# A change to a kernel

A Trainium2 kernel in raw Bass. Each change is traced through the code before it is run; then its result is given, and at the end why.

## The inputs

From the reference program:

~~~python
kernel_name = 'mk_decoder_postln_d2_seqx_r4_266c80'
~~~

The reference program's inputs, by name, type and shape:

~~~text
x: float32 [16, 128, 256]
ctx_1024: float32 [16, 128, 256]
L0_attn_q: float32 [256]
L0_attn_k: float32 [256]
L0_attn_log_decay: float32 [16]
L0_attn_norm_weight: float32 [256]
L0_attn_o_w: float32 [256, 256]
L0_xattn_Wq: float32 [256, 256]
L0_xattn_bq: float32 [256]
L0_xattn_Wk: float32 [256, 256]
L0_xattn_bk: float32 [256]
L0_xattn_Wv: float32 [256, 256]
L0_xattn_bv: float32 [256]
L0_xattn_Wo: float32 [256, 256]
L0_xattn_bo: float32 [256]
L0_ffn_w_gate: float32 [704, 256]
L0_ffn_w_up: float32 [704, 256]
L0_ffn_w_down: float32 [256, 704]
L1_attn_gamma1: float32 [256]
L1_attn_beta1: float32 [256]
L1_attn_wq: float32 [256, 16, 16]
L1_attn_wk: float32 [256, 16, 16]
L1_attn_wv: float32 [256, 16, 16]
L1_attn_wo: float32 [16, 16, 256]
L1_attn_w1: float32 [256, 1024]
L1_attn_b1: float32 [1024]
L1_attn_w2: float32 [1024, 256]
L1_attn_b2: float32 [256]
L1_xattn_Wq: float32 [256, 256]
L1_xattn_bq: float32 [256]
L1_xattn_Wk: float32 [256, 256]
L1_xattn_bk: float32 [256]
L1_xattn_Wv: float32 [256, 256]
L1_xattn_bv: float32 [256]
L1_xattn_Wo: float32 [256, 256]
L1_xattn_bo: float32 [256]
L1_ffn_gate_w: float32 [256, 8]
L1_ffn_gate_b: float32 [8]
L1_ffn_w1: float32 [8, 256, 512]
L1_ffn_b1: float32 [8, 512]
L1_ffn_w2: float32 [8, 512, 256]
L1_ffn_b2: float32 [8, 256]
~~~

## The kernel

This version passes the check below. Parts that the changes do not touch are left out, as marked.

~~~python
from contextlib import ExitStack
import numpy as np
import concourse.bass as bass
from concourse import mybir
ALU = mybir.AluOpType
ACT = mybir.ActivationFunctionType
AX = mybir.AxisListType
F32 = mybir.dt.float32
U32 = mybir.dt.uint32
P = 128
B = 16
D = 256
H = 16
DH = D // H
NS = 6
HC = P // DH
F0 = 704
F0C = 6
FH = F0 // 2
F1 = 1024
F1C = F1 // P
E = 8
EH = 512
EHC = EH // P
UP = 2 * EH + EHC
EW_N = UP + EHC * D
# ... lines 27 to 33 left out
HR = 32
# ... lines 35 to 38 left out
XW = D + 1
BATCHES = [range(0, 8), range(8, 16)]
REGION = [len(b) * P for b in BATCHES]
TILES = [2 * len(b) + E - 1 for b in BATCHES]
TILE_OF = [(b, j) for b in range(len(BATCHES)) for j in range(TILES[b])]
NT = len(TILE_OF)
# ... lines 45 to 49 left out
         ("q1", 2 * D), ("kv1", 4 * D), ("wo1", 2 * D), ("w1", 2 * F1), ("w2", F1C * D),
         ("q2", 2 * D), ("kv2", 4 * D), ("o2", 2 * D), ("gate", 2 * E)]
# ... lines 52 to 58 stand in the diff
    for name, n in table:
        out[name] = (at, at + n)
# ... lines 61 to 63 left out
    def __init__(self, at, prior, full, out, also=0):
        self.at, self.prior, self.full, self.out, self.also = at, prior, full, out, also
# ... lines 66 to 87 left out
    at = [j for j, step in enumerate(steps) if step == name][i]
# ... lines 89 to 92 left out
    def wait_ge(self, sem, value):
        if value > self.passed.get(sem.name, 0):
            self.passed[sem.name] = value
            self.e.wait_ge(sem, value)
# ... lines 97 to 102 left out
def piece(pe=0.0, fills=(), work=(), needs=(), alone=False):
    return pe, fills, work, needs, alone
def plan_attention(n, a, rope):
    K, V, Q = (n, "xT", a), (n, "kv", a), (n, "q", a)
    load = a and n + NS < B
# ... lines 108 to 110 left out
        yield piece(work=[("d", 0.42, None), ("P", 0.95, None)], needs=[V])
        yield piece(work=[("D", 0.84, None), ("P", 0.95, None)])
        yield piece(work=[("D", 0.42, None)])
# ... lines 114 to 123 left out
    yield piece(work=[*[("s", 0.5, None)] * load, ("D", 0.41, (n, "done", a))])
def plan_sample(n):
    y, gu, w1 = (n, "y"), [(n, "gu", j) for j in range(2)], [(n, "w1", j) for j in range(2)]
    yield piece(work=[("D", 0.72, None), ("A", 0.7, None)], needs=[(n, "x")], alone=n < NS)
    yield piece(1.31, [y], [("D", 0.15, None), ("p", 0.57, (n, "root")), ("A", 0.37, y)])
    yield piece(work=[("D", 1.34, None), ("P", 0.57, None)], needs=[(n, "root")])
    yield piece(work=[("D", 0.41, None)])
    yield from plan_attention(n, 0, True)
    yield piece(work=[("D", 1.6, None), ("A", 0.42, None)])
    yield piece(work=[("D", 1.33, None)])
# ... lines 134 to 136 left out
    yield piece(work=[("A", 0.47, None), ("D", 1.07, None), ("p", 0.79, (n, "hq"))], needs=[(n, "h")], alone=True)
    yield piece(work=[("D", 0.42, gu[1]), ("D", 1.95, None)], needs=[(n, "silu")])
    yield piece(work=[("A", 0.47, None), ("D", 1.07, None), ("P", 0.79, None)])
    yield piece(0.66, [(n, "hqT")], [("A", 0.9, (n, "hqT"))], [(n, "hq")])
    yield piece(2.9, [(n, "dn")], [("D", 0.41, (n, "dn")), ("D", 0.87, None), ("P", 0.57, None)], ["wdn"])
    yield piece(work=[("D", 1.27, None), ("P", 0.66, None)])
    yield piece(work=[("D", 0.41, None)])
# ... lines 144 to 149 left out
    yield piece(work=[("p", 0.72, (n, "twice")), ("D", 0.41, None)])
    load = n + NS < B
# ... lines 152 to 155 left out
    yield piece(work=[("D", 1.3, None), ("P", 0.57, None)], needs=[(n, "twice")])
    yield piece(work=[("D", 0.41, None)])
# ... lines 158 to 161 left out
def plan_weights():
    for i in range(9):
        yield piece(work=[("D", 2.25, None), ("A", 0.63, ("abs", i))], needs=[("w4", i // 4), *[("wq", i - 2)] * (i > 1)],
                    alone=True)
        yield piece(work=[("D", 1.4, None), ("P", 1.2, ("wq", i)) if i % 2 else ("D", 0.7, ("wq", i))],
                    needs=[("abs", i)])
# ... lines 168 to 175 left out
    yield piece(work=[("S", 0.5, "wdn")])
def batch_of(n):
    return next(b for b, samples in enumerate(BATCHES) if n in samples)
def plan_fold():
    for a in range(2):
        yield piece(work=[("A", 0.5, ("spread", a))], needs=[("w", a), *[("F", "bo", 0)] * a], alone=True)
        yield piece(0.9, [("F", "bo", a)], [("D", 0.41, ("F", "bo", a))])
def plan_router():
    for n in range(B):
# ... lines 185 to 211 stand in the diff
        for at in range(lo, lo + TILES[b] + 2):
            if at < lo + TILES[b]:
                yield "turn", at
                yield from after.get(("rows", at), [])
            if lo < at <= lo + TILES[b]:
                yield "up", at - 1
                yield from after.get(("load up", at - 1), [])
            if at >= lo + 2:
# ... lines 220 to 238 stand in the diff
            before = HOME["store"][x][1]
# ... lines 240 to 250 stand in the diff
        yield from (("fetch", n) for n in samples)
        for n in samples:
            yield "join", n
            if n > samples[0]:
                yield "finish", n - 1
        yield "finish", samples[-1]
# ... lines 257 to 269 stand in the diff
        self.part, self.at, self.engine, self.before, self.needs = part, at, engine, before, needs
        self.fills, self.steps, self.end = fills, [], None
def works_of(part, pieces):
    chain, out = None, []
    for at, (pe, fills, work, needs, alone) in enumerate(pieces):
        chain, new = None if alone else chain, True
        for engine, us, name in [("PE", pe, None)] * (pe > 0) + list(work):
            if not (out and out[-1].at == at and out[-1].engine == engine):
                out.append(Work(part, at, engine.upper(), chain, list(needs) if new or alone else [],
                                fills if engine == "PE" else ()))
            out[-1].steps.append((us, name))
            if engine.isupper():
                chain, new = out[-1], False
# ... lines 283 to 296 stand in the diff
        left, at, out = list(empty), now, []
        for name in names:
            if name[1] in PAIRS:
                b = min(range(7), key=lambda b: (max(left[b:b + 2]), b % 2))
# ... lines 301 to 308 left out
            out.append((b, n))
        return at, out
# ... lines 311 to 318 stand in the diff
                if x.before is not None:
                    ready = max(ready, x.before.end + (2 * HOP if x.before.engine == "PE" else HOP))
                at, spots = ready if engine == "L" else max(ready, free.get(engine, 0.0)), []
                if x.fills:
                    at, spots = places(x.fills, at)
                rank = (round(at, 3), p == len(parts) - 1, ready)
# ... lines 325 to 328 left out
        rank, x, at, spots = best
# ... lines 330 to 332 left out
        for us, name in x.steps:
            at += us
            if name is not None:
                there[name] = at
# ... lines 337 to 339 left out
        for name in x.fills:
            there["f", *name] = at + HOP
# ... lines 342 to 353 stand in the diff
    R, nR = spans(ROWS)
    C, nC = spans(COLS)
    T, nT = spans(CONST)
# ... lines 357 to 363 stand in the diff
            return ctx.enter_context(nc.sbuf_tensor(name, [P, *shape], dtype))
        def sem(name):
            return ctx.enter_context(nc.semaphore(name))
        def sems(name, n=NS):
            return [sem(f"{name}{i}") for i in range(n)]
# ... lines 369 to 377 left out
        k_ = lambda name: cst[:, T[name][0]:T[name][1]]
        ident = k_("ident")
        mask8 = k_("mask8")
# ... lines 381 to 385 left out
        XA, Z, AT, XT, XB = (slot_rows[:, :, i, :] for i in range(5))
        XT = XT.rearrange("p s (c k) -> p s c k", c=2)
        Y = sb("Y", NS, D)
        cT = sb("cT", NS, 2, P)
        VS = sb("VS", NS, VP)
        PT_all = sb("PT", NS * PTW)
        KB_all = sb("KB", NS * 1024)
        PT = [PT_all[:, s * PTW:(s + 1) * PTW] for s in range(NS)]
        KB = [KB_all[:, s * 1024:(s + 1) * 1024] for s in range(NS)]
        stat = sb("stat", NS, 9)
        sm = sb("sm", NS, 2, 3, 24)
        X6 = sb("X6", NS, XW)
# ... lines 398 to 400 left out
        EW = [sb(f"EW{i}", EW_N) for i in range(2)]
        work = sb("work", 2 * XW + 4 * D + 2 * EHC * P)
        at = 0
        XS, XST, YB, HM = [], [], [], []
        for buffers, width in ((XS, XW), (XST, D), (YB, D), (HM, EHC * P)):
            for i in range(2):
# ... lines 407 to 413 stand in the diff
        gm = sb("gm", 2)
        mx8 = sb("mx8", B, 8)
        ix8 = sb("ix8", 8, dtype=U32)
# ... lines 417 to 422 left out
        idx = sb("idx", B, 2, dtype=U32)
        base = sb("base", len(BATCHES), E)
        cnt = sb("cnt", 2, E)
        below = sb("below", NTMAX, E)
        tcol = sb("tcol", 3, NTMAX)
        tab = [sb(f"tab{b}", 2, TILES[b], dtype=U32) for b in range(len(BATCHES))]
# ... lines 429 to 441 stand in the diff
        vector, scalar, gpsimd = sems("vector"), sems("scalar"), sems("gpsimd")
        wxn_ready, wabs_ready, wy_ready, wq_even, wq_odd = (sem(n) for n in (
            "wxn_ready", "wabs_ready", "wy_ready", "wq_even", "wq_odd"))
# ... lines 445 to 451 stand in the diff
            return ap.rearrange("p (a b) -> p a b", b=n)
        def bc(ap, *shape):
            return ap.to_broadcast([ap.shape[0], *shape])
        def slot(n):
            return n % NS
# ... lines 457 to 463 stand in the diff
            return PT[s][:, 0:D], PT[s][:, D:2 * D]
        def fp4_h(s, j):
# ... lines 466 to 488 left out
        raw = [(EW[0][:, 0:F0C * D], F0C * D), (EW[1][:, 0:F0C * D], F0C * D), (work[:, 0:2 * F0], 2 * F0)]
        wq_tmp = [(v[:, 0:512], v[:, 512:1024]) for v in (work[:, 2 * F0:2 * F0 + 1024], spare[:, 0:1024])]
        ws = spare[:, 1024:1024 + 192].rearrange("p (a b c) -> p a b c", a=2, b=3)
        wq_parts = [(i, lo, min(512, n - lo)) for i, (_, n) in enumerate(raw) for lo in range(0, n, 512)]
        def wq_part(i, width):
            return tuple(v[:, 0:width] for v in wq_tmp[i % 2])
# ... lines 495 to 502 stand in the diff
                return KB_all[:, 3 * D * j:3 * D * (j + 1)]
# ... lines 504 to 510 stand in the diff
                k.wait_ge(emptied[b], n)
        def mm(k, o, pairs):
            for i, (a, b) in enumerate(pairs):
                last = k.e.matmul(o, a, b, start=(i == 0), stop=(i == len(pairs) - 1))
            return last
        def pe_transpose(k, u, src, n=2):
            for c in range(n):
                last = k.e.transpose(ps[:, u.at, c * P:(c + 1) * P], src[:, c * P:(c + 1) * P], ident)
            last.then_inc(filled[u.at], 1)
        def pe_scores(k, pair, lhsT, rhs, rows_):
            for c in range(NC):
                for n in range(NR):
                    lane, at = slice(n * HR, n * HR + rows_), pair[n // 2].at + n % 2
                    last = k.e.matmul(ps[:, at, c * P:(c + 1) * P], lhsT[lane, c * P:(c + 1) * P],
                                      rhs[lane, c * P:(c + 1) * P], start=True, stop=True)
                    if c == NC - 1:
                        last.then_inc(filled[at], 1)
        def pe_attention(k, n, a, X, rope):
# ... lines 529 to 536 left out
            k.wait_ge(ld_c[s], 16 * (turn(n) + 1))
# ... lines 538 to 549 left out
            for name, made, src in (("kT", "kv", rowsK(s)), ("qT", "q", rowsQ(s))):
# ... lines 551 to 556 left out
                k.wait_ge(memsets, 4 + NS)
# ... lines 558 to 581 left out
            for i in range(H):
# ... lines 583 to 586 left out
                last = k.e.matmul(ps[lane:lane + HR, u.at, c:c + P], VS[:, s, h * (DH + 1):h * (DH + 1) + HR],
                                  exps(s, a, i // HC)[:, i % HC * P:(i % HC + 1) * P], start=True, stop=True)
            last.then_inc(filled[u.at], 1)
# ... lines 590 to 611 left out
        def pe_sample(k, n):
# ... lines 613 to 633 left out
            for j in range(2):
# ... lines 635 to 641 left out
                last.then_inc(filled[u.at], 1)
# ... lines 643 to 652 left out
            last.then_inc(filled[u.at], 1)
# ... lines 654 to 673 left out
            last.then_inc(filled[u.at], 1)
# ... lines 675 to 682 left out
            for c in range(2):
                last = k.e.matmul(o[:, c, :], AT[:, s, c * P:(c + 1) * P], V1(s)[:, c, :], start=True, stop=True)
            last.then_inc(filled[u.at], 1)
# ... lines 686 to 691 left out
            for c in range(2):
                last = k.e.matmul(o[:, c, :], qpT(s)[:, c, :], S1(s)[:, c, :], start=True, stop=True)
            last.then_inc(filled[u.at], 1)
# ... lines 695 to 709 left out
            for m in range(2):
# ... lines 711 to 713 left out
                for j in range(4):
                    lo = (4 * m + j) * P
                    last = mm(k, ps[:, u.at, j * P:(j + 1) * P], [(w1[:, c, lo:lo + P], XT[:, s, c, :])
                                                                 for c in range(2)])
                last.then_inc(filled[u.at], 1)
# ... lines 719 to 729 left out
        def pe_weights(k):
# ... lines 731 to 733 left out
            for i in range(2):
                rows6 = v3(raw[i][0], D)
                for c in range(2):
                    for j in range(2):
# ... lines 738 to 741 left out
                        for m in range(3 * j, 3 * j + 3):
                            last = k.e.transpose(ps[:, u.at, (m - 3 * j) * P:(m - 3 * j) * P + kw[m]],
                                                 rows6[0:kw[m], m, c * P:(c + 1) * P], ident[0:kw[m], 0:kw[m]])
                        last.then_inc(filled[u.at], 1)
                    yield
            rows2 = v3(raw[2][0], F0)
            for m in range(F0C):
# ... lines 749 to 752 left out
                for i in range(2):
                    last = k.e.transpose(ps[0:kw[m], u.at, i * P:(i + 1) * P], rows2[:, i, m * P:m * P + kw[m]], ident)
                last.then_inc(filled[u.at], 1)
# ... lines 756 to 758 left out
        def pe_fold(k):
            for a in range(2):
                u, wo = F["bo", a], v3(w("o" + "02"[a]), D)
                yield
                claim(k, u)
                k.wait_ge(spread, 2 * a + 2)
                k.wait_ge(ld_w[1 + a], 16)
                mm(k, ps[:, u.at, 0:D], [(bv_all[:, c, :], wo[:, c, :]) for c in range(2)]).then_inc(filled[u.at], 1)
                yield
        def pe_router(k):
            wg3 = v3(w("gate"), E)
            for n in range(B):
# ... lines 771 to 782 left out
                u = u_["rank"]
                claim(k, u)
                k.wait_ge(picked, 2 * n + 1)
# ... lines 786 to 792 stand in the diff
        def pe_bias(k):
            for n in range(B):
                u = U[n]["gT"]
                claim(k, u)
                k.wait_ge(picked, 2 * n + 2)
                k.e.transpose(ps[0:E, u.at, 0:P], gates[:, n % 2, :], ident).then_inc(filled[u.at], 1)
                yield
                u, y = U[n]["b2"], U[n]["gT"]
                claim(k, u)
                k.wait_ge(emptied[y.at], y.out)
                k.wait_ge(ld_b2, 16)
                k.e.matmul(ps[:, u.at, 0:D], gT[0:E, :], b2m[0:E, :], start=True, stop=True).then_inc(filled[u.at], 1)
                yield
        def pe_tiles(k):
            for what, x in tile_turns():
                if what == "turn":
                    u, (i, y, uses) = M["xT", x], HOME["rows"][x]
                    claim(k, u)
                    k.wait_ge(ld_xs[i], 16 * uses)
                    pe_transpose(k, u, XS[i])
                elif what == "up":
# ... lines 814 to 817 left out
                    k.wait_ge(ld_up[i], 16 * uses)
                    for c4 in range(EHC):
                        last = mm(k, ps[:, u.at, c4 * P:(c4 + 1) * P],
                                  [(w1[:, c, c4 * P:(c4 + 1) * P], xT[:, c, :]) for c in range(2)])
                    last.then_inc(filled[u.at], 1)
                elif what == "down":
# ... lines 824 to 827 left out
                    k.wait_ge(ld_down[i], 16 * uses)
# ... lines 829 to 831 left out
        def pe_start(k):
# ... lines 833 to 835 left out
            k.e.matmul(ps[:, u.at, 0:2], k_("block"), par[:, 0:2], start=True, stop=True).then_inc(filled[u.at], 1)
# ... lines 837 to 843 left out
        def dve_norm(k, n, ln, src, dst):
            s = slot(n)
            v = stat[:, s, :]
            k.wait_ge(gpsimd[s], count(GPSIMD, n, "root", ln))
# ... lines 848 to 864 left out
        def dve_attention(k, n, a, X, rope, xout):
# ... lines 866 to 869 left out
            k.wait_ge(memsets, 4 + NS)
# ... lines 871 to 918 left out
            if a and turn(n):
                k.wait_ge(saved[s], 16 * turn(n))
            dve_norm(k, n, (1, 6)[a], Z[:, s, :], xout)
            yield
        def dve_sample(k, n):
            e, s, u_ = k.e, slot(n), U[n]
            for c in range(2):
                k.wait_ge(ld_xT[s], 16 * (turn(n) + 1))
# ... lines 927 to 936 left out
            k.wait_ge(ld_x[s], 16 * (turn(n) + 1))
# ... lines 938 to 990 left out
            e.tensor_tensor(S1(s)[:, :, 0:P], o[:, :, 0:P], bc(k_("block").unsqueeze(1), 2, P), ALU.mult)
# ... lines 992 to 998 left out
            e.tensor_tensor(AT[:, s, :].rearrange("p (c h d) -> p c h d", c=2, h=HC),
                            o[:, :, 0:P].rearrange("p c (h d) -> p c h d", h=HC),
                            bc(inv.unsqueeze(3), 2, HC, DH), ALU.mult).then_inc(emptied[u.at], 1)
# ... lines 1002 to 1016 left out
            e.tensor_tensor(Z[:, s, :], ps[:, u.at, 0:D], r("b2"), ALU.add).then_inc(emptied[u.at], 1)
# ... lines 1018 to 1026 left out
        def dve_weights(k):
            for i, (f, lo, width) in enumerate(wq_parts):
                part, tmp, small = raw[f][0][:, lo:lo + width], wq_part(i, width), lambda j: ws[:, i % 2, j, :]
                k.wait_ge((*ld_gu, ld_dn)[f], 16)
                if i >= 2:
                    k.wait_ge(wq_odd if i % 2 else wq_even, i // 2)
                dve_fp4_head(k, part, width, tmp, small, wxn_ready)
                yield
                k.wait_ge(wabs_ready, i + 1)
                if i % 2:
                    dve_fp4_tail(k, tmp).then_inc(wy_ready, 1)
                else:
                    k.after(k.step(dve_fp4_tail(k, tmp)))
                    dve_fp4_scale(k, part, width, tmp, small).then_inc(wq_even, 1)
                yield
            for piece in range(4 + F0C // 2 + 1):
                yield
        def dve_fold(k):
            for a in range(2):
                u, bo = F["bo", a], r("bo" + "02"[a])
                yield
                k.wait_ge(filled[u.at], u.full)
                k.wait_ge(ld_row, 16)
                k.e.tensor_tensor(bo, bo, ps[:, u.at, 0:D], ALU.add).then_inc(emptied[u.at], 1)
                yield
        def dve_router(k):
            e = k.e
            for n in range(B):
# ... lines 1055 to 1077 left out
                e.tensor_copy(X6[:, slot(n), D:XW], k_("dest")[:, 2 * n:2 * n + 1])
# ... lines 1079 to 1081 left out
                run = k_(f"region{b}") if n == BATCHES[b][0] else base[:, b, :]
                placed = k.step(e.tensor_tensor(lg[:, :], ps[:, u.at, 0:E], run, ALU.add))
                e.tensor_tensor(base[:, b, :], ps[:, u.at, E:2 * E], run, ALU.add).then_inc(emptied[u.at], 1)
                k.after(placed)
                k.after(k.step(e.tensor_tensor(pos[:, :, :], sel[:, :, :], bc(lg[:, :].unsqueeze(1), 2, E), ALU.mult)))
                k.after(k.step(e.tensor_reduce(posf[:, :], pos[:, :, :], AX.X, ALU.add)))
# ... lines 1088 to 1094 stand in the diff
        def dve_table(k, b):
            e, nt, last = k.e, TILES[b], BATCHES[b][-1]
            c, end, region = cnt[:, 0, :], cnt[:, 1, :], k_(f"region{b}")
            hit, tiles = below[0:1, 0:nt, :], k_("tiles")[0:1, 0:nt]
            owner, gone, rows_ = (tcol[0:1, i, 0:nt] for i in range(3))
            u = U[last]["rank"]
# ... lines 1101 to 1116 left out
        def dve_bias(k):
            for n in range(B):
# ... lines 1119 to 1125 stand in the diff
        def dve_join(k):
            e = k.e
            for what, n in join_turns():
                v, rows_ = mv2[:, n, :], join_rows(n)
                x6 = rows_[:, 2 * D:3 * D]
                if what == "join":
                    k.wait_ge(fetched[n], 16)
                    for i in range(2):
                        e.scalar_tensor_tensor(out=x6, in0=rows_[:, i * D:(i + 1) * D], scalar=mx8[:, n, i:i + 1], in1=x6,
                                               op0=ALU.mult, op1=ALU.add).then_inc(joined, 1)
                        k.wait_ge(joined, 2 * n + i + 1)
                    dve_stats(k, v, x6, 1e-5).then_inc(var6, 1)
                elif what == "finish":
                    k.wait_ge(root6, n + 1)
                    e.tensor_scalar(x6, x6, v[:, 6:7], v[:, 7:8], ALU.subtract, ALU.mult).then_inc(out_ready, 1)
                yield
        def dve_tiles(k):
            for what, x in tile_turns():
# ... lines 1144 to 1153 stand in the diff
            e, u, oT = k.e, start_fill, v3(w("oT"), D)
            k.wait_ge(lam_exp, 1)
# ... lines 1156 to 1172 left out
        def act_attention(k, n, a, rope):
# ... lines 1174 to 1189 left out
            e.activation(KT(s), ps[:, u.at, :], ACT.Identity, scale=k_("kkeep"),
                         bias=k_("kminus")).then_inc(emptied[u.at], 1)
# ... lines 1192 to 1223 left out
        def act_sample(k, n):
# ... lines 1225 to 1292 left out
        def act_weights(k):
# ... lines 1294 to 1312 left out
        def act_fold(k):
            for a in range(2):
                k.wait_ge(memsets, 2)
                k.wait_ge(ld_col, 16)
                if a:
                    k.wait_ge(filled[F["bo", 0].at], F["bo", 0].full)
                for c in range(2):
                    k.e.activation(bv_all[:, c, :], ones[:, :], ACT.Identity, scale=c_("bv" + "02"[a])[:, c:c + 1],
                                   bias=0.0).then_inc(spread, 1)
                yield
                yield
        def act_router(k):
            for n in range(B):
                act_copy(k, U[n]["x6T"], x6T[:, :, :])
# ... lines 1327 to 1333 stand in the diff
                if n == BATCHES[batch_of(n)][-1]:
                    yield
        def act_bias(k):
            for n in range(B):
                u = U[n]["gT"]
                k.wait_ge(filled[u.at], u.full)
                k.e.copy(gT[0:E, :], ps[0:E, u.at, 0:P]).then_inc(emptied[u.at], 1)
                yield
                yield
        def act_tiles(k):
            for what, x in tile_turns():
                if what == "turn":
                    act_copy(k, M["xT", x], XST[x % 2])
                elif what == "down":
                    u, (i, before, uses) = M["y", x], HOME["store"][x]
                    k.wait_ge(filled[u.at], u.full)
                    k.wait_ge(ys_stored[i], 16 * (uses - 1))
                    k.e.copy(YB[i], ps[:, u.at, 0:D]).then_inc(emptied[u.at], 1)
                elif what == "up":
                    u, i = M["h", x], HOME["load up"][x][0]
                    k.wait_ge(filled[u.at], u.full)
                    for c4 in range(EHC):
                        lo = 2 * EH + c4
                        ins = k.e.activation(HM[x % 2][:, c4, :], ps[:, u.at, c4 * P:(c4 + 1) * P], ACT.Relu,
                                             bias=EW[i][:, lo:lo + 1])
                    ins.then_inc(emptied[u.at], 1)
                yield
# ... lines 1361 to 1401 left out
        def pool_sample(k, n):
# ... lines 1403 to 1451 left out
        def pool_weights(k):
            for i, (f, lo, width) in enumerate(wq_parts):
                yield
                if i % 2:
                    m = width // DH
                    part, y = v3(raw[f][0][:, lo:lo + width], DH), v3(wq_part(i, width)[1], DH)
                    k.wait_ge(wy_ready, i // 2 + 1)
                    k.e.tensor_tensor(part, y, bc(ws[:, 1, 1, 0:m].unsqueeze(2), m, DH), ALU.mult).then_inc(wq_odd, 1)
                yield
            for piece in range(4 + F0C // 2 + 1):
                yield
        def pool_router(k):
            for n in range(B):
                b = batch_of(n)
                yield
                yield
# ... lines 1468 to 1486 stand in the diff
                    k.wait_ge(var6, n + 1)
                    pool_root(k, mv2[:, n, :]).then_inc(root6, 1)
                yield
        def pool_tiles(k):
            for what, x in tile_turns():
                if what == "store":
                    u, i = M["y", x], HOME["store"][x][0]
# ... lines 1494 to 1500 stand in the diff
            e = k.e
            e.memset(mhalf[:, :], -0.5).then_inc(memsets, 1)
# ... lines 1503 to 1513 left out
        def sp_xT(k, n):
            k.e.dma_start(Y[:, slot(n), :], rows_of(xTg, n)).then_inc(ld_xT[slot(n)], 16)
        def sp_rows(k, n):
            k.e.dma_start(XA[:, slot(n), :], rows_of(xg, n)).then_inc(ld_x[slot(n)], 16)
        def sp_ctx(k, n):
            k.e.dma_start(cT[:, slot(n), :, :].rearrange("p a b -> p (a b)"), rows_of(cTg, n)).then_inc(ld_c[slot(n)], 16)
        def sp_attention(k, n, a, rope):
            load = a and n + NS < B
# ... lines 1522 to 1532 left out
        def sp_sample(k, n):
# ... lines 1534 to 1544 left out
            yield from sp_attention(k, n, 1, False)
        def sp_weights(k):
            for piece in range(2 * len(wq_parts) + 4 + F0C // 2):
                yield
            u = WU["wdn", F0C - 1]
            k.wait_ge(filled[u.at], u.full)
# ... lines 1551 to 1557 stand in the diff
                yield
                u = U[n]["b2"]
                k.wait_ge(emptied[u.at], u.out)
                k.e.dma_start(token_rows(n)[:, 2 * D:3 * D], X6[:, slot(n), 0:D]).then_inc(saved[slot(n)], 16)
                yield
        def sp_join(k):
            for what, n in join_turns():
                b = batch_of(n)
                if what == "fetch":
                    k.wait_ge(tab_ready, len(BATCHES))
                    k.wait_ge(saved[slot(n)], 16 * (turn(n) + 1))
                    for x in range(NT):
                        if TILE_OF[x][0] == b:
                            k.wait_ge(ys_stored[HOME["store"][x][0]], 16 * HOME["store"][x][2])
                    k.e.dma_start(join_rows(n), token_rows(n)).then_inc(fetched[n], 16)
                elif what == "finish":
# ... lines 1574 to 1589 stand in the diff
                    v = k.e.value_load(tab[b][0:1, 0, j:j + 1], min_val=0, max_val=E * REGION[b] + (TILES[b] - 1) * P)
                    k.e.dma_start(XS[i], xs_d[b][bass.ds(v, P), :]).then_inc(ld_xs[i], 16)
                elif what == "load up":
                    if y is not None:
                        k.wait_ge(emptied[M["h", y].at], M["h", y].out)
                    expert[x] = k.e.value_load(tab[b][0:1, 1, j:j + 1], min_val=0, max_val=(E - 1) * P)
                    k.e.dma_start(EW[i][:, 0:UP], moe_w[bass.ds(expert[x], P), 0:UP]).then_inc(ld_up[i], 16)
                elif what == "load down":
                    if y is not None:
                        k.wait_ge(filled[M["y", y].at], M["y", y].full)
                    k.e.dma_start(EW[i][:, UP:EW_N], moe_w[bass.ds(expert[x], P), UP:EW_N]).then_inc(ld_down[i], 16)
                yield
        def sp_start(k):
# ... lines 1603 to 1613 left out
            e.dma_start(row[:, :], rows.partition_broadcast(P)).then_inc(ld_row, 16)
# ... lines 1615 to 1621 left out
            for b, lo, n in zero_parts:
                flat = xs_d[b].rearrange("r w -> (r w)").rearrange("(a d) -> a d", d=D)
                e.dma_start(flat[lo:lo + n, :], zeros[0:n, :]).then_inc(zeroed, 16)
        def in_order(engine, parts):
            for who in order[engine]:
                next(parts[who], None)
            for part in parts:
                for piece in part:
                    pass
        def slots_of(k, sample):
            def one(s):
                for n in range(s, B, NS):
                    yield from sample(k, n)
            return [one(s) for s in range(NS)]
        def idle():
            yield from ()
        block = ctx.enter_context(nc.Block())
        @block.tensor
# ... lines 1640 to 1666 stand in the diff
    from concourse.bass_utils import run_bass_kernel_spmd
    a = {k: np.asarray(v) for k, v in inputs.items()}
# ... lines 1669 to 1683 left out
    rows = {"bk0": a["L0_xattn_bk"], "bq0": a["L0_xattn_bq"], "bo0": a["L0_xattn_bo"], "b2": a["L1_attn_b2"],
# ... lines 1685 to 1697 left out
    cos = np.cos(cat([ang, ang], 1)).astype(np.float32)
    sin = np.sin(cat([ang, ang], 1)).astype(np.float32)
    sin[:, :DH // 2] = -sin[:, :DH // 2]
    head = np.arange(P) // DH
    const = {"cos": cos, "sin": sin, "ident": np.eye(P, dtype=np.float32),
             "block": (head[:, None] == head[None, :]).astype(np.float32),
             "mask8": (head[:, None] == np.arange(HC)[None, :]).astype(np.float32),
             "iota": np.tile(np.arange(E, dtype=np.float32), (P, 1)),
# ... lines 1706 to 1714 stand in the diff
    arrays = {
        "xg": a["x"].reshape(B * P, D), "xTg": image_t(a["x"]), "cTg": image_t(a["ctx_1024"]),
        "wts": cat([chunks(w[n]) for n, _ in WCOLS], 1), "w4gu": w4gu, "w4dn": w4dn,
        "rows": cat([rows[n] for n, _ in ROWS]), "cols": cat([cols[n] for n, _ in COLS], 1),
        "const": cat([const[n] for n, _ in CONST], 1), "moe_w": moe, "moe_b2": a["L1_ffn_b2"],
# ... lines 1720 to 1723 left out
    args = [nc.dram_tensor(k, v.shape, mybir.dt.from_np(v.dtype), kind="ExternalInput").ap()
            for k, v in arrays.items()]
    args.append(nc.dram_tensor("out", (B * P, D), F32, kind="ExternalOutput").ap())
# ... lines 1727 to 1729 left out
~~~

## The check

Each version is built for the chip and then run in the instruction-level simulator with its race detector on. The run must end, and the outputs must be finite and agree with the reference within bounds. A version can fail by a data race, a semaphore race, a deadlock, NaN or inf, wrong values, a read of memory that it has not written, or a refusal by the build. The simulator fills memory that was never written with NaN and refuses most reads of bytes that still belong to an earlier tile. The race detector takes semaphore waits and drains, with what follows from them, as order. Queue order serves between TensorE's matmuls and transposes, except in the row-tile case below; on another engine it does not order a compute instruction's write after an earlier compute instruction's read, whatever the distance. It also counts as data races, when nothing orders them, two engines on one PSUM bank and 32-partition quadrant, reads included; two matmuls from different row tiles of one tiling mode into one bank and quadrant; and two Pool instructions in which different Q7 cores both read or both write the same 16 partitions, the cores being counted from each operand's start partition. A wait on an engine's compute instruction covers its earlier compute instructions. Most reads of SBUF or PSUM bytes last written under another tensor's name are refused, padding included.

## Change 1, to the kernel above

~~~diff
--- before.py
+++ after.py
@@ -52,7 +52,7 @@
 ROWS = [("bk0", D), ("bq0", D), ("bo0", D), ("b2", D), ("bk2", D), ("bq2", D), ("bo2", D),
         ("gb", E)]
 COLS = [("q", 2), ("k", 2), ("ld", 2), ("nw", 2), ("gamma", 2), ("beta", 2), ("b1", F1C), ("bv0", 2), ("bv2", 2)]
-CONST = [("cos", DH), ("sin", DH), ("ident", P), ("block", P), ("mask8", HC), ("dest", 2 * B), ("dump", 4), ("iota", E), ("kkeep", 1),
+CONST = [("cos", DH), ("sin", DH), ("ident", P), ("block", P), ("mask8", HC), ("dest", 2 * B), ("dump", 8), ("iota", E), ("kkeep", 1),
          ("kminus", 1), ("before", P), ("region0", E), ("region1", E), ("tiles", NTMAX)]
 def spans(table):
     at, out = 0, {}
@@ -185,27 +185,35 @@
         yield piece(0.25, [(n, "x6T")], [("A", 0.36, (n, "x6T"))], [(n, "done", 1)], True)
         yield piece(0.37, [(n, "lg")], [("D", 0.2, (n, "lg")), ("D", 0.4, None), ("A", 0.21, None)])
         yield piece(work=[("D", 2.05, (n, "routed"))], needs=[("f", n - 2, "gT")] * (n > 1))
-        yield piece(0.4, [(n, "rank")], [("D", 0.78, (n, "rank")), ("P", 1.16, None), ("L", 2.6, (n, "half sent"))],
-                    [(n - 2, "sent")] * (n > 1))
-        yield piece(work=[("P", 1.4, None), ("L", 2.6, (n, "sent"))], needs=[(n, "half sent")], alone=True)
+        yield piece(0.4, [(n, "rank")], [("D", 0.78, (n, "rank")), ("P", 1.16, None), ("Q", 0.5, None),
+                                         ("L", 2.4, (n, "half sent"))])
         if n == BATCHES[batch_of(n)][-1]:
             yield piece(work=[("D", 2.6, ("table", batch_of(n)))], needs=[(n, "rank")], alone=True)
-ROOM = {"rows": (2, 4), "load up": (2, 6), "load down": (2, 6), "store": (2, 4)}
+def plan_second():
+    for n in range(B):
+        yield piece(work=[("P", 1.4, None), ("Q", 0.5, None), ("L", 2.4, (n, "sent"))], needs=[(n, "half sent")], alone=True)
+ROOM = {"rows": (2, 5), "load up": (2, 6), "load down": (2, 6), "store": (2, 5)}
 def homes(what):
     last, uses, out = {}, {}, []
     for x, (b, j) in enumerate(TILE_OF):
-        i = j % ROOM[what][b == len(BATCHES) - 1]
+        i = j % ROOM[what][0] if b < len(BATCHES) - 1 else (j + ROOM[what][0]) % ROOM[what][1]
         uses[i] = uses.get(i, 0) + 1
         out.append((i, last.get(i), uses[i]))
         last[i] = x
     return out
 HOME = {what: homes(what) for what in ROOM}
+def first(what, x):
+    y = HOME[what][x][1]
+    return y is None or TILE_OF[y][0] < TILE_OF[x][0]
+def early(what, x):
+    return TILE_OF[x][0] > 0 and HOME[what][x][1] is None
 def tile_turns():
     kinds, after = ("rows", "load up", "load down"), {}
     for what in kinds:
         for x in range(NT):
-            after.setdefault((what, HOME[what][x][1]), []).append((what, x))
-    new = sorted((x, kinds.index(what), what) for kind in kinds for what, x in after[kind, None])
+            if not first(what, x):
+                after.setdefault((what, HOME[what][x][1]), []).append((what, x))
+    new = sorted((x, kinds.index(what), what) for what in kinds for x in range(NT) if first(what, x) and not early(what, x))
     for b in range(len(BATCHES)):
         lo = TILE_OF.index((b, 0))
         yield from ((what, x) for x, kind, what in new if TILE_OF[x][0] == b)
@@ -220,19 +228,22 @@
                 yield "down", at - 2
                 yield from after.get(("load down", at - 2), [])
                 yield "store", at - 2
-def plan_tiles():
-    for what, x in tile_turns():
+def early_turns():
+    for x in range(NT):
+        yield from ((what, x) for what in ("rows", "load up", "load down") if early(what, x))
+def plan_tiles(turns=tile_turns):
+    for what, x in turns():
         xT, h, y = (("M", k, x) for k in ("xT", "h", "y"))
         if what in ("rows", "load up", "load down"):
             b, y = TILE_OF[x][0], HOME[what][x][1]
             last = {"rows": [("f", "M", "xT", y), ("M", "placed", y)], "load up": [("M", "h", y)],
                     "load down": [("f", "M", "y", y)]}[what]
-            yield piece(work=[("S", 0.6 if what == "load down" else 1.1, None),
-                              ("L", {"rows": 3.2, "load up": 4.6, "load down": 5.0}[what], (what, x))], alone=True,
+            yield piece(work=[("S", 0.6 if what == "load down" else 1.1, None), ("Q", 0.4 if what == "rows" else 1.45, None),
+                              ("L", 2.7, (what, x))], alone=True,
                         needs=[("table", b), *[(n, "sent") for n in BATCHES[b]], *last * (y is not None)])
         elif what == "turn":
             yield piece(0.3, [xT], [("d", 0.15, ("M", "placed", x)), ("A", 0.37, xT)],
-                        [("rows", x), *[("stored", x - 4)] * (x > 3)], True)
+                        [("rows", x), *[("stored", x - 8)] * (x > 7)], True)
         elif what == "up":
             yield piece(1.85, [h], [("A", 1.48, h)], [xT, ("load up", x)], True)
         elif what == "down":
@@ -240,11 +251,11 @@
             yield piece(1.78, [y], [("A", 0.37, y)],
                         [h, ("load down", x), *[("stored", before)] * (before is not None)], True)
         else:
-            yield piece(work=[("P", 1.2, None), ("L", 2.6, ("stored", x))], needs=[y], alone=True)
+            yield piece(work=[("P", 1.2, None), ("Q", 0.45, None), ("L", 2.8, ("stored", x))], needs=[y, ("M", "placed", x)], alone=True)
 def plan_bias():
     for n in range(B):
         yield piece(0.13, [(n, "gT")], [("A", 0.33, (n, "gT"))], [(n, "routed")], True)
-        yield piece(0.5, [(n, "b2")], [("D", 0.43, (n, "b2")), ("S", 0.5, None), ("L", 2.6, (n, "saved"))],
+        yield piece(0.5, [(n, "b2")], [("D", 0.43, (n, "b2")), ("S", 0.5, None), ("Q", 0.4, None), ("L", 2.6, (n, "saved"))],
                     [(n, "sent"), "wdn"])
 def join_turns():
     for samples in BATCHES:
@@ -257,13 +268,13 @@
 def plan_join():
     for what, n in join_turns():
         if what == "fetch":
-            yield piece(work=[("S", 0.5, None), ("L", 2.6, (n, "fetched"))], alone=True,
+            yield piece(work=[("S", 0.5, None), ("Q", 1.1, None), ("L", 2.4, (n, "fetched"))], alone=True,
                         needs=[(n, "saved"), ("table", len(BATCHES) - 1),
                                *(("stored", x) for x in range(NT) if TILE_OF[x][0] == batch_of(n))])
         elif what == "join":
             yield piece(work=[("D", 1.75, None), ("P", 0.57, (n, "last root"))], needs=[(n, "fetched")], alone=True)
         else:
-            yield piece(work=[("D", 0.41, None), ("S", 0.5, None), ("L", 2.0, (n, "out"))], needs=[(n, "last root")],
+            yield piece(work=[("D", 0.41, None), ("S", 0.5, None), ("Q", 0.4, None), ("L", 2.0, (n, "out"))], needs=[(n, "last root")],
                         alone=True)
 class Work:
     def __init__(self, part, at, engine, before, needs, fills=()):
@@ -283,14 +294,14 @@
     return out
 PAIRS = {"score": True, "prob": True, "gu": False, "hqT": False}
 def orders_of(parts, there):
+    order = {engine: [] for engine in ("PE", "D", "A", "P", "S")}
     queues = []
     for p, pieces in enumerate(parts):
         queues.append({})
         for x in works_of(p, pieces):
-            queues[p].setdefault(x.engine, []).append(x)
+            queues[p].setdefault(x.engine if x.engine in order else (x.engine, x.at), []).append(x)
     banks, fills, where, empty, free = Banks(), {}, {}, [0.0] * 8, {}
     empty[START_BANK], start = 5.0, banks.use(START_BANK, 1, False)
-    order = {engine: [] for engine in ("PE", "D", "A", "P", "S")}
     done = {engine: [0] * len(parts) for engine in order}
     never = 1e9
     def places(names, now):
@@ -311,8 +322,9 @@
     while True:
         best = None
         for p, q in enumerate(queues):
-            for engine, line in q.items():
+            for line in q.values():
                 x = line[0]
+                engine = x.engine
                 if x.before is not None and x.before.end is None or any(name not in there for name in x.needs):
                     continue
                 ready = max([0.0] + [there[name] + HOP for name in x.needs])
@@ -342,12 +354,14 @@
         x.end = at
         if x.engine != "L":
             free[x.engine] = at
+        if x.engine in order:
             order[x.engine] += [x.part] * (x.at + 1 - done[x.engine][x.part])
             done[x.engine][x.part] = x.at + 1
         q = queues[x.part]
-        q[x.engine].pop(0)
-        if not q[x.engine]:
-            del q[x.engine]
+        key = x.engine if x.engine in order else (x.engine, x.at)
+        q[key].pop(0)
+        if not q[key]:
+            del q[key]
     return order, fills, start
 def decoder_kernel(nc, xg, xTg, cTg, wts, w4gu, w4dn, rows, cols, const, moe_w, moe_b2, zeros, out):
     W, nW = spans(WCOLS)
@@ -357,7 +371,8 @@
     there = {(s, "x"): 6.5 + 2.0 * s for s in range(NS)} | {("w4", i): 18.0 + 4.0 * i for i in range(3)} | {
         ("w", 0): 14.0, ("w", 1): 45.0}
     order, fills, start_fill = orders_of([*(plan_slot(s) for s in range(NS)), plan_weights(), plan_fold(), plan_router(),
-                                          plan_bias(), plan_join(), plan_tiles()], there)
+                                          plan_second(), plan_bias(), plan_join(), plan_tiles(early_turns), plan_tiles()],
+                                         there)
     U, M, WU, F = fills, fills["M"], fills["W"], fills["F"]
     with ExitStack() as ctx:
         def sb(name, *shape, dtype=F32):
@@ -407,7 +422,7 @@
                 buffers.append(work[:, at:at + width])
                 at += width
         XST, HM = ([v.rearrange("p (c k) -> p c k", k=P) for v in buffers] for buffers in (XST, HM))
-        place = sb("place", 4, dtype=U32)
+        place = sb("place", 8, dtype=U32)
         mv2 = sb("mv2", B, 9)
         lg = sb("lg", E)
         pr = sb("pr", E)
@@ -429,13 +444,13 @@
         ps = ctx.enter_context(nc.psum_tensor("ps", [P, 8, 512], F32))
         xs_rows = [-(-(E * REGION[b] + TILES[b] * P) // (2 * P)) * 2 * P for b in range(len(BATCHES))]
         xs_d = [nc.dram_tensor(f"xs_d{b}", (xs_rows[b], XW), F32, kind="Internal").ap() for b in range(len(BATCHES))]
-        ys_d = [nc.dram_tensor(f"ys_d{b}", (4 * P + 3 * P * len(BATCHES[b]), D), F32, kind="Internal").ap()
+        ys_d = [nc.dram_tensor(f"ys_d{b}", (8 * P + 3 * P * len(BATCHES[b]), D), F32, kind="Internal").ap()
                 for b in range(len(BATCHES))]
         filled, emptied = sems("filled", 8), sems("emptied", 8)
         ld_col, ld_cst, ld_row, ld_dn, ld_b2 = (sem("ld_" + n) for n in ("col", "cst", "row", "dn", "b2"))
         ld_w, ld_gu, ld_xT, ld_x, ld_c = sems("ld_w", 3), sems("ld_gu", 2), sems("ld_xT"), sems("ld_x"), sems("ld_c")
         ld_up, ld_down = sems("ld_up", 6), sems("ld_down", 6)
-        ld_xs, ys_stored = sems("ld_xs", 4), sems("ys_stored", 4)
+        ld_xs, ys_stored = sems("ld_xs", 5), sems("ys_stored", 5)
         stored, zeroed = sem("stored"), sem("zeroed")
         memsets, lam_exp, par_qk, oT_ready, lam_ready, spread = (sem(n) for n in (
             "memsets", "lam_exp", "par_qk", "oT_ready", "lam_ready", "spread"))
@@ -445,7 +460,7 @@
         lg_ready, pr_ready, picked, idx_ready, tab_ready, redirected, placed, joined, var6, root6, out_ready = (
             sem(n) for n in ("lg_ready", "pr_ready", "picked", "idx_ready", "tab_ready", "redirected", "placed", "joined",
                              "var6", "root6", "out_ready"))
-        scattered, saved = sems("scattered", 2), sems("saved")
+        scattered, saved = sems("scattered"), sems("saved")
         fetched = sems("fetched", B)
         vector_step = sem("vector_step")
         def v3(ap, n):
@@ -457,7 +472,7 @@
         def turn(n):
             return n // NS
         def sent(n):
-            return 32 * (n // 2 + 1)
+            return 32 * (turn(n) + 1)
         def exps(s, a, p):
             return slot_rows[:, s, a:a + 4, :].rearrange("p a b -> p (a b)") if p else PT[s][:, 0:2 * NC * P]
         def fp4_x(s):
@@ -495,8 +510,8 @@
         gu_ready = WU["wgu", 1, 1, 1]
         dn_ready = WU["wdn", F0C - 1]
         EW += [PT_all[:, i * EW_N:(i + 1) * EW_N] for i in range(3)] + [KB_all[:, 0:EW_N]]
-        YB += [KB_all[:, EW_N + i * D:EW_N + (i + 1) * D] for i in range(2)]
-        XS += [KB_all[:, EW_N + 2 * D + i * XW:EW_N + 2 * D + (i + 1) * XW] for i in range(2)]
+        YB += [KB_all[:, EW_N + i * D:EW_N + (i + 1) * D] for i in range(3)]
+        XS += [KB_all[:, EW_N + 3 * D + i * XW:EW_N + 3 * D + (i + 1) * XW] for i in range(3)]
         def join_rows(n):
             j = n - BATCHES[-1][0]
             if j >= 0:
@@ -504,7 +519,7 @@
             return slot_rows[:, :, :, :].rearrange("p s a b -> p (s a b)")[:, 3 * D * n:3 * D * (n + 1)]
         def token_rows(n):
             b = batch_of(n)
-            lo = 4 * P + 3 * P * (n - BATCHES[b][0])
+            lo = 8 * P + 3 * P * (n - BATCHES[b][0])
             return ys_d[b][lo:lo + 3 * P, :].rearrange("(p k) d -> p (k d)", k=3)
         def claim(k, u):
             for b, n in u.prior.items():
@@ -786,7 +801,6 @@
                 k.e.matmul(ps[:, u.at, 0:E], k_("before"), mask[:, :], start=True, stop=True)
                 k.e.matmul(ps[:, u.at, E:2 * E], ones[:, :], mask[:, :], start=True, stop=True).then_inc(
                     filled[u.at], 1)
-                yield
                 yield
                 if n == BATCHES[batch_of(n)][-1]:
                     yield
@@ -1088,7 +1102,6 @@
                 k.wait_ge(emptied[u.at], u.out)
                 e.tensor_copy(idx[:, n, :], posf[:, :]).then_inc(idx_ready, 1)
                 yield
-                yield
                 if n == BATCHES[b][-1]:
                     dve_table(k, b)
                     yield
@@ -1119,7 +1132,7 @@
                 u = U[n]["b2"]
                 yield
                 k.wait_ge(filled[u.at], u.full)
-                k.wait_ge(scattered[n % 2], sent(n))
+                k.wait_ge(scattered[slot(n)], sent(n))
                 x6 = X6[:, slot(n), 0:D]
                 k.e.tensor_tensor(x6, x6, ps[:, u.at, 0:D], ALU.add).then_inc(emptied[u.at], 1)
                 yield
@@ -1144,10 +1157,10 @@
                 if what == "turn":
                     i, y, uses = HOME["rows"][x]
                     k.wait_ge(ld_xs[i], 16 * uses)
-                    if x > 3:
-                        store, y, uses = HOME["store"][x - 4]
+                    if x > 7:
+                        store, y, uses = HOME["store"][x - 8]
                         k.wait_ge(ys_stored[store], 16 * uses)
-                    k.e.tensor_tensor(place[:, x % 4:x % 4 + 1], XS[i][:, D:XW], k_("dump")[:, x % 4:x % 4 + 1],
+                    k.e.tensor_tensor(place[:, x % 8:x % 8 + 1], XS[i][:, D:XW], k_("dump")[:, x % 8:x % 8 + 1],
                                       ALU.max).then_inc(placed, 1)
                 yield
         def dve_start(k):
@@ -1327,7 +1340,6 @@
                 yield
                 k.wait_ge(lg_ready, n + 1)
                 k.e.activation(pr[:, :], lg[:, :], ACT.Exp).then_inc(pr_ready, 1)
-                yield
                 yield
                 yield
                 yield
@@ -1468,19 +1480,21 @@
                 yield
                 k.wait_ge(zeroed, 16 * len(zero_parts))
                 k.wait_ge(idx_ready, n + 1)
-                if n > 1:
-                    k.wait_ge(scattered[n % 2], sent(n - 2))
+                if n >= NS:
+                    k.wait_ge(scattered[slot(n)], sent(n - NS))
                 k.e.indirect_dma_start(xs_d[b], bass.IndirectOffsetOnAxis(ap=idx[:, n, 0:1], axis=0), X6[:, slot(n), :],
-                                       None).then_inc(scattered[n % 2], 16)
-                yield
-                k.wait_ge(scattered[n % 2], sent(n) - 16)
+                                       None).then_inc(scattered[slot(n)], 16)
+                yield
+                if n == BATCHES[b][-1]:
+                    yield
+        def pool_second(k):
+            for n in range(B):
+                k.wait_ge(scattered[slot(n)], sent(n) - 16)
                 k.e.tensor_copy(X6[:, slot(n), D:XW], k_("dest")[:, 2 * n + 1:2 * n + 2]).then_inc(redirected, 1)
                 k.wait_ge(redirected, n + 1)
-                k.e.indirect_dma_start(xs_d[b], bass.IndirectOffsetOnAxis(ap=idx[:, n, 1:2], axis=0), X6[:, slot(n), :],
-                                       None).then_inc(scattered[n % 2], 16)
-                yield
-                if n == BATCHES[b][-1]:
-                    yield
+                k.e.indirect_dma_start(xs_d[batch_of(n)], bass.IndirectOffsetOnAxis(ap=idx[:, n, 1:2], axis=0),
+                                       X6[:, slot(n), :], None).then_inc(scattered[slot(n)], 16)
+                yield
         def pool_join(k):
             for what, n in join_turns():
                 if what == "join":
@@ -1494,7 +1508,7 @@
                     k.wait_ge(placed, x + 1)
                     k.wait_ge(emptied[u.at], u.out)
                     k.e.indirect_dma_start(ys_d[TILE_OF[x][0]],
-                                           bass.IndirectOffsetOnAxis(ap=place[:, x % 4:x % 4 + 1], axis=0), YB[i],
+                                           bass.IndirectOffsetOnAxis(ap=place[:, x % 8:x % 8 + 1], axis=0), YB[i],
                                            None).then_inc(ys_stored[i], 16)
                 yield
         def pool_start(k):
@@ -1551,7 +1565,7 @@
             k.e.dma_start(b2m[0:E, :], moe_b2).then_inc(ld_b2, 16)
             yield
         def sp_router(k):
-            for piece in range(5 * B + len(BATCHES)):
+            for piece in range(4 * B + len(BATCHES)):
                 yield
         def sp_bias(k):
             for n in range(B):
@@ -1574,16 +1588,16 @@
                     k.wait_ge(out_ready, n + 1)
                     k.e.dma_start(rows_of(out, n), join_rows(n)[:, 2 * D:3 * D]).then_inc(stored, 16)
                 yield
-        def sp_tiles(k):
+        def sp_tiles(k, turns):
             expert = {}
-            for what, x in tile_turns():
+            for what, x in turns():
                 b, j = TILE_OF[x]
                 if what in ("rows", "load up", "load down"):
                     i, y, uses = HOME[what][x]
                     k.wait_ge(tab_ready, b + 1)
                 if what == "rows":
-                    for n in BATCHES[b][-2:]:
-                        k.wait_ge(scattered[n % 2], sent(n))
+                    for n in BATCHES[b][-NS:]:
+                        k.wait_ge(scattered[slot(n)], sent(n))
                     if y is not None:
                         k.wait_ge(filled[M["xT", y].at], M["xT", y].full)
                         k.wait_ge(placed, y + 1)
@@ -1640,27 +1654,27 @@
         def _(e):
             k = Program(e, None)
             pe_start(k)
-            in_order("PE", [*slots_of(k, pe_sample), pe_weights(k), pe_fold(k), pe_router(k), pe_bias(k), idle(), pe_tiles(k)])
+            in_order("PE", [*slots_of(k, pe_sample), pe_weights(k), pe_fold(k), pe_router(k), idle(), pe_bias(k), idle(), idle(), pe_tiles(k)])
         @block.vector
         def _(e):
             k = Program(e, vector_step)
             dve_start(k)
-            in_order("D", [*slots_of(k, dve_sample), dve_weights(k), dve_fold(k), dve_router(k), dve_bias(k), dve_join(k), dve_tiles(k)])
+            in_order("D", [*slots_of(k, dve_sample), dve_weights(k), dve_fold(k), dve_router(k), idle(), dve_bias(k), dve_join(k), idle(), dve_tiles(k)])
         @block.scalar
         def _(e):
             k = Program(e, None)
             act_start(k)
-            in_order("A", [*slots_of(k, act_sample), act_weights(k), act_fold(k), act_router(k), act_bias(k), idle(), act_tiles(k)])
+            in_order("A", [*slots_of(k, act_sample), act_weights(k), act_fold(k), act_router(k), idle(), act_bias(k), idle(), idle(), act_tiles(k)])
         @block.gpsimd
         def _(e):
             k = Program(e, None)
             pool_start(k)
-            in_order("P", [*slots_of(k, pool_sample), pool_weights(k), idle(), pool_router(k), idle(), pool_join(k), pool_tiles(k)])
+            in_order("P", [*slots_of(k, pool_sample), pool_weights(k), idle(), pool_router(k), pool_second(k), idle(), pool_join(k), idle(), pool_tiles(k)])
         @block.sync
         def _(e):
             k = Program(e, None)
             sp_start(k)
-            in_order("S", [*slots_of(k, sp_sample), sp_weights(k), idle(), sp_router(k), sp_bias(k), sp_join(k), sp_tiles(k)])
+            in_order("S", [*slots_of(k, sp_sample), sp_weights(k), idle(), sp_router(k), idle(), sp_bias(k), sp_join(k), sp_tiles(k, early_turns), sp_tiles(k, tile_turns)])
             k.wait_ge(stored, 16 * B)
 def kernel(**inputs):
     import concourse.bacc as bacc
@@ -1706,9 +1720,9 @@
              "before": np.triu(np.ones((P, P), np.float32), 1),
              "region0": np.tile(np.arange(E, dtype=np.float32) * REGION[0], (P, 1)),
              "region1": np.tile(np.arange(E, dtype=np.float32) * REGION[1], (P, 1)),
-             "dest": np.stack([4 * P + 3 * (P * (n - BATCHES[batch_of(n)][0]) + np.arange(P)) + i for n in range(B)
+             "dest": np.stack([8 * P + 3 * (P * (n - BATCHES[batch_of(n)][0]) + np.arange(P)) + i for n in range(B)
                                for i in range(2)], 1).astype(np.float32),
-             "dump": (P * np.arange(4)[None, :] + np.arange(P)[:, None]).astype(np.float32),
+             "dump": (P * np.arange(8)[None, :] + np.arange(P)[:, None]).astype(np.float32),
              "tiles": np.tile(np.arange(NTMAX, dtype=np.float32), (P, 1)),
              "kkeep": (np.arange(P) % HR < DH).astype(np.float32)[:, None],
              "kminus": -(np.arange(P) % HR == DH).astype(np.float32)[:, None]}
~~~

### Trace

1. The diff, in order.
- `dump` in `CONST` goes from 4 to 8 columns.
- `plan_router` drops a piece, and `plan_second` takes it. `ROOM` for rows and store goes from 4 to 5, `homes` rotates batch 1, and `first` and `early` are new.
- `early_turns` is new. `plan_tiles` takes a turn list, and its lag goes from 4 to 8.
- "Q" steps are added in the plans. `orders_of` keys the queues of other engines by (engine, at).
- `place` goes to 8, `ys_d` gets 8*P dump rows, `ld_xs` and `ys_stored` go to 5, and `scattered` goes from 2 to NS=6.
- `sent` becomes 32*(turn+1). YB and XS gain one buffer each in `KB_all`, and `token_rows` starts at 8*P.
- One yield is removed in each of the PE, DVE and ACT routers, `sp_router` counts 4*B, and the Pool router is split.
- The `dve_bias`, `dve_tiles` and `sp_tiles` waits, the part lists and the host constants change.

2. Yield counts against pieces. `plan_router` now has x6T, lg, routed and rank per sample, plus a table piece at n=7 and n=15. The Pool router has two yields, a third, the scatter, then a fourth, plus one for a last sample: 4. The ACT router has one yield before the Exp and three after it: 4. PE and DVE each lose one from a matching five, and SP runs 4*16+2=66. `pool_second` does the work of n and then yields, one piece per sample, matching `plan_second`. The counts agree.

3. Part lists. The plan has six slots, then weights 6, fold 7, router 8, second 9, bias 10, join 11, early 12, tiles 13. PE has router, idle, bias, idle, idle, tiles. D has router, idle, bias, join, idle, tiles. A matches PE. P has weights, idle, router, second, idle, join, idle, tiles. S has weights, idle, router, idle, bias, join, early, tiles. Each list has 14 entries in the plan's order.

4. Do "Q" works break `orders_of`? "Q" is not in `order`, so its key is ("Q", at). The guarded block skips `order` and `done`, and `key` is computed the same way for pop and del. A Q work's `before` is its piece's preceding S or P work, whose end must exist. `free["Q"]` is set like any other. No lookup fails.

5. Homes. TILES are 23 and 23, NT=46. Rows in batch 0 use i=j%2, so slot 0 ends with x=22 (use 12) and slot 1 with x=21 (use 11). Batch 1 uses (j+2)%5: x=23,24,25 take slots 2,3,4 with no predecessor and are early. x=26 takes slot 0 after 22, x=27 takes slot 1 after 21, x=28 takes slot 2 after 23. Loads use (j+2)%6: 23..26 are early in slots 2..5, 27 follows 22 and 28 follows 21. `tile_turns` gives batch 1 first the turns that are first but not early, rows 26, 27 and loads 27, 28. The rest follow their predecessor through `after`. Every x is issued exactly once.

6. Does `expert[x]` exist where "load down" reads it, with two separate dicts? Load up and load down share ROOM (2, 6), so their earliness is equal. The early list yields up before down for one x, and so does the sorted `new` list. Later ones have up after `up y` and down after `down y`, a later turn. The key is always in the same generator's dict.

7. Scatter semaphores. Sample 0: first scatter takes `scattered[0]` to 16, `pool_second` waits 32-16=16, second takes it to 32. Sample 6 has turn 1: its scatter waits sent(0)=32, reaches 48, the second waits 48 and reaches 64. Sample 15 has slot 3, turn 2, and ends at 96. Can sample 8's increments meet a wait of 32 for sample 2? Pool issues sample 8's scatter only after `scattered[2]` has reached 32. Each slot has one DMA in flight per semaphore, as the Trainium skill's DMA page advises.

8. X6's address column. DVE writes the first destination before `idx_ready`. Pool waits the full first scatter before its `tensor_copy`, then waits `redirected` n+1 before the second. The reuse by sample n+6 sits behind `k.wait_ge(saved[s], 16 * turn(n))` on DVE. That save follows the bias addition, which waits sent(n). So decoupling the second scatter leaves no early overwrite.

9. Do rows loads still follow all scatters? Batch 0 waits samples 2..7: 32 on slots 2..5, and 64 on slots 0 and 1, which includes samples 0 and 1. Batch 1 waits 10..15: 64 on slots 4 and 5, 96 on slots 0..3, covering 8 and 9. Every row writer is included.

10. Could two scatters in flight conflict in `xs_d`? The row positions come from `base` and the rank, so each token has its own row. The old code also let sample n-1's second overlap sample n's first.

11. Early loads overwrite PT and KB. Are those slots finished? `tab_ready` 2 follows sample 15's rank, and the router takes samples in order, so each slot's last sample has produced its x6. The first early turn is rows 23, which also waits sample 15's scatters before loads 23..26 follow on SP. Batch 0's tiles, possibly still running, use EW, XS and YB 0 and 1 only, outside PT and KB.

12. KB layout: EW_N = 1028+1024 = 2052. YB 2..4 take 2052..2820, and XS 2..4 take 2820..3591, below 6144. `join_rows` for batch 1 overlays all this from column 0. The fetch waits every batch 1 store. Each store follows ACT's YB copy, PE's reads and, through `placed`, DVE's XS read.

13. `place` and the dump rows. Turn 8 waits store 0: `ys_stored[0]` at 16. Store 2 is the next increment there, and ACT waits 16 before refilling YB[0], so only store 0 can meet it. Turn 45 waits store 37: j=14, slot 1. Column x%8 is free then, and dump rows repeat only at distance 8, ordered by that wait. Dump indices reach 1023 and destinations start at 1024, so `max` is right. `ys_d` has 1024+3072 rows, and the last destination is 4095.

14. `ld_xs` reuse: rows 28 waits xT 23 filled and `placed` 24, and both readers had passed `ld_xs[2]` at 16. Rows 26 waits the same for 22. Batch 0's fetch waits `ys_stored[0]` at 192. Store 26, the thirteenth use, can be issued only after ACT's wait of 192.

15. Can SP or Pool block in a cycle? Early pieces need table 1 and all sent of batch 1 in the plan, so they are likely placed after the saves those wait for at run time. Second pieces need "half sent", so they follow the first scatter on Pool. The plan's sample part has no need for "saved"; the wait itself is old. Turn x waits store x-8, well behind the two-tile pipeline.

16. Growth is 32 bytes for `dump` and `place` together and 6 semaphores. The printed semaphores come to under the 256 on the core, of which some are reserved. Operands keep legal engines.

17. Weighing: no fault was found. The riskiest access is the early load into PT and KB while batch 0 tiles run; `k.wait_ge(tab_ready, b + 1)` with the six `scattered` waits closes it. Remaining doubt lies in the generated order and the left-out plan lines. The forecast is a pass.

Verdict before the run: it passes the check (chance of passing: 83 in 100).

### Result

The version passed the check. It also gave the right result on a Trainium2 chip.

## Why change 1 passed

A near version deadlocked:

~~~text
DeadlockException: Deadlock detected!
simulate(): machine quiescent with 15 timeline(s) still parked — deadlock:
  Core 0: DVE waits for PL, PL waits for DVE.
  Core 0: DVE is stuck at I-9409 (TensorScalarPtr, kernel.py:1153): root6 (Sem206) is 6 and must be >= 7. PL I-12407 (TensorTensor, kernel.py:1377) would add 1, but comes 3 instructions after I-12402, where PL is stuck; 9 more instructions would add to it.
  Core 0: PL is stuck at I-12402 (EventSemaphore, just before kernel.py:1510): placed (Sem203) is 27 and must be >= 28. DVE I-9412 (
~~~

From that version to this one:

~~~diff
--- before.py
+++ after.py
@@ -186,6 +186,6 @@
         yield piece(0.37, [(n, "lg")], [("D", 0.2, (n, "lg")), ("D", 0.4, None), ("A", 0.21, None)])
         yield piece(work=[("D", 2.05, (n, "routed"))], needs=[("f", n - 2, "gT")] * (n > 1))
-        yield piece(0.4, [(n, "rank")], [("D", 0.78, (n, "rank")), ("P", 1.16, None), ("Q", 0.5, None), ("L", 2.4, (n, "half sent"))],
-                    )
+        yield piece(0.4, [(n, "rank")], [("D", 0.78, (n, "rank")), ("P", 1.16, None), ("Q", 0.5, None),
+                                         ("L", 2.4, (n, "half sent"))])
         if n == BATCHES[batch_of(n)][-1]:
             yield piece(work=[("D", 2.6, ("table", batch_of(n)))], needs=[(n, "rank")], alone=True)
@@ -239,6 +239,6 @@
             last = {"rows": [("f", "M", "xT", y), ("M", "placed", y)], "load up": [("M", "h", y)],
                     "load down": [("f", "M", "y", y)]}[what]
-            yield piece(work=[("S", 0.6 if what == "load down" else 1.1, None),
-                              ("Q", {"rows": 0.4, "load up": 1.45, "load down": 1.45}[what], None), ("L", 2.7, (what, x))], alone=True,
+            yield piece(work=[("S", 0.6 if what == "load down" else 1.1, None), ("Q", 0.4 if what == "rows" else 1.45, None),
+                              ("L", 2.7, (what, x))], alone=True,
                         needs=[("table", b), *[(n, "sent") for n in BATCHES[b]], *last * (y is not None)])
         elif what == "turn":
@@ -252,5 +252,5 @@
                         [h, ("load down", x), *[("stored", before)] * (before is not None)], True)
         else:
-            yield piece(work=[("P", 1.2, None), ("Q", 0.45, None), ("L", 2.8, ("stored", x))], needs=[y], alone=True)
+            yield piece(work=[("P", 1.2, None), ("Q", 0.45, None), ("L", 2.8, ("stored", x))], needs=[y, ("M", "placed", x)], alone=True)
 def plan_bias():
     for n in range(B):
~~~

The fragile place is the cross-engine order made by `orders_of`. `pool_tiles` waits `k.wait_ge(placed, x + 1)`, and `placed` is raised by DVE's turn.

In the plan that turn's DVE work is the lowercase step `("d", 0.15, ("M", "placed", x))`. Lowercase steps do not carry the chain, so the ACT copy, `up`, `down` and `y` can all be planned before it. With `needs=[y]`, a store may enter Pool's order before its turn enters DVE's.

The near version shows this. Pool was stuck on `placed` 27 of 28, the store of tile 27. DVE was stuck on `root6` 6 of 7, in "finish" of sample 6. Pool's next `root6` increment stood 3 instructions behind its own wait. For `placed` the message names DVE's I-9412 before it is cut. That number is past I-9409, where DVE is stuck, so DVE's turn 27 stood behind that finish.

This version has `needs=[y, ("M", "placed", x)]`. The store is now planned only after turn x has entered DVE's order, so this planned pair cannot cross. The rule comes from the code: a runtime wait that the plan omits can be ordered into a cycle.

The kernel before the change also planned the store with only `needs=[y]`. No printed line protects it in batch 1; its generated order likely happened to agree. The other hunks of the near diff only reformat.

The trace in hindsight. The forecast was right, but its reasons miss the decisive place. Step 15 asked about a cycle between SP and Pool, checked early pieces, second pieces and turn x against store x-8, and never tested store x against `placed` x+1. Step 12 used `placed` only as protection for data. Step 13 is false: "the last destination is 4095". The last `dest` is 1024 + 3*1023 + 1 = 4094; 4095 is the third row, holding x6. The slot, semaphore, KB and growth counts recompute correctly. Step 15 also found no need for "saved" in the plan's sample part and only noted that the wait is old. The result settles step 17's doubt about the generated order for this build; the chip result was right too.

To carry over. When engine orders are generated from a plan and a change deepens rings or moves pieces, check whether each runtime wait, such as Pool's store on DVE's `placed`, is covered in the plan by a need or by the chain, above all where the producer is a step that does not carry the chain.
